# A change to a kernel

A Trainium2 kernel in raw Bass. Each change is traced through the code before it is run; then its result is given, and at the end why.

## The inputs

From the reference program:

~~~python
kernel_name = 'mk_xattn_ffn_d1_seqx_r4_00b82a'
~~~

The reference program's inputs, by name, type and shape:

~~~text
x: float32 [8, 100, 512]
ctx_2048: float32 [8, 361, 512]
L0_xattn_Wq: float32 [512, 512]
L0_xattn_Wk: float32 [512, 512]
L0_xattn_Wv: float32 [512, 512]
L0_ffn_gate_w: float32 [16, 512]
L0_ffn_w_gate: float32 [16, 352, 512]
L0_ffn_w_up: float32 [16, 352, 512]
L0_ffn_w_down: float32 [16, 512, 352]
~~~

## The kernel

This version passes the check below. Parts that the changes do not touch are left out, as marked.

~~~python
from contextlib import ExitStack
import concourse.bass as bass
from concourse import mybir
F32 = mybir.dt.float32
F32R = mybir.dt.float32r
F16 = mybir.dt.float16
ALU = mybir.AluOpType
ACT = mybir.ActivationFunctionType
AX = mybir.AxisListType
P = 128
LN_EPS = 1e-5
RMS_EPS = 1e-6
TOP_K = 6
def xattn_moe_program(nc, x, ctx_t, w_kvq, gate_t, w_moe, eye, out_t):
    B, N, D = x.shape
    _, _, KT, M = ctx_t.shape
    E = gate_t.shape[2]
    TILES = w_moe.shape[0]
    FE = TILES * P // E
    H = 32
    HD = D // H
    HV = HD + 1
    T = B * N
    NH = T // 2
    MT = [(0, P), (P, P), (2 * P, M - 2 * P)]
    PAIRS = H // 2
    HG = 4
    GH = H // HG
    UNITS = HG * len(MT)
    KQ = 4
    TR = 9
    PER = 11
    EPER = PER * P // FE
    ITER = TILES // PER
    assert PER * P == EPER * FE and ITER * PER == TILES and D == KT * P and T == 2 * NH
    GROUPS = [(0, 4), (4, 8), (8, 11)]
    HSLOT = [0, 1, 2, 3, 4, 5, 6, 7, 1, 2, 3]
    WR = 4
    CASES = [(0, 0), (0, 1), (1, 0)]
    scratch = nc.dram_tensor("combine_scratch", (E, T), F32, kind="Internal").ap()
    with ExitStack() as ctx:
        def sem(name):
            return ctx.enter_context(nc.semaphore(name))
        def tensors(stack):
            return (lambda name, shape, dt=F32: stack.enter_context(nc.sbuf_tensor(name, shape, dt)),
                    lambda name, shape, dt=F32: stack.enter_context(nc.psum_tensor(name, shape, dt)))
        staging = ExitStack()
        sb, _ = tensors(staging)
        w_raw = sb("w_raw", [P, 3, KT, D])
        staging.close()
        sb, _ = tensors(ctx)
        y_sum = sb("y_sum", [P, KT, T])
        h_parts = [sb("h_hi", [P, KT, T], F32R), sb("h_lo", [P, KT, T], F32R)]
        id32 = sb("id32", [P, P])
        id16 = sb("id16", [P, P], F16)
        gate_w = sb("gate_w", [P, KT, E])
        cw = sb("cw", [N, E])
        cw_t = sb("cw_t", [E, T])
        minus_half = sb("minus_half", [P, H])
        rms_eps = sb("rms_eps", [P, H])
        ln_eps = sb("ln_eps", [P, 1])
        carrier = sb("carrier", [1, 1])
        att = ExitStack()
        sb, ps = tensors(att)
        w_parts = [sb("w_hi", [P, 3, KT, D], F32R), sb("w_lo", [P, 3, KT, D], F32R)]
        c_raw = sb("c_raw", [P, KT, M])
        c_parts = [sb("c_hi", [P, KT, M], F32R), sb("c_lo", [P, KT, M], F32R)]
        xin = sb("xin", [N, D])
        xres = sb("xres", [N, D])
        xn = sb("xn", [N, D])
        xt = sb("xt", [P, KT, N])
        x_parts = [sb("xt_hi", [P, KT, N], F32R), sb("xt_lo", [P, KT, N], F32R)]
        stats_x, mv_x, rstd_xb = sb("stats_x", [N, 6]), sb("mv_x", [N, 2]), sb("rstd_xb", [N, 2])
        stats_h, mv_h, rstd_hb = sb("stats_h", [N, 6]), sb("mv_h", [N, 2]), sb("rstd_hb", [N, 2])
        sq = sb("sq", [P, D])
        ss = sb("ss", [P, 2, H])
        ms = sb("ms", [P, H])
        rinv = sb("rinv", [P, 2, H])
        kn = sb("kn", [P, D])
        stack4 = [sb(f"stack4_{i}", [P, H, 4, HD], F16) for i in range(2)]
        k_t = [sb(f"k_t{i}", [P, PAIRS, M], F16) for i in range(2)]
        q_blk = [sb(f"q_blk{i}", [P, PAIRS, 2 * N], F16) for i in range(2)]
        v_ext = [sb(f"v_ext{i}", [P, 3, H, HV]) for i in range(2)]
        probs = [sb(f"probs{i}", [P, GH * N]) for i in range(2)]
        o_inv = sb("o_inv", [N, 2, GH])
        x1 = [sb(f"x1_{i}", [N, D]) for i in range(2)]
        hn = sb("hn", [N, D])
        ht = sb("ht", [P, KT, N])
        lg = sb("lg", [N, E])
# ... lines 90 to 102 left out
        sb, ps = tensors(ctx)
# ... lines 104 to 113 left out
        y_bank = ps("y_bank", [P, 4, 512])
        eye_in, gate_in = sem("eye_in"), sem("gate_in")
        w_in = [sem(f"w_in{i}") for i in range(3)]
        ctx_in, x_in, xres_in = sem("ctx_in"), sem("x_in"), sem("xres_in")
        consts = sem("consts")
        id16_made = sem("id16_made")
        w_hi_made, w_lo_made = sem("w_hi_made"), sem("w_lo_made")
        c_hi_made, c_lo_made = sem("c_hi_made"), sem("c_lo_made")
        bn_x, var_x, rstd_x, xn_made = sem("bn_x"), sem("var_x"), sem("rstd_x"), sem("xn_made")
        xt_made, x_hi_made, x_lo_made = sem("xt_made"), sem("x_hi_made"), sem("x_lo_made")
        kq_done, v_done = sem("kq_done"), sem("v_done")
        sq_made, ss_made, ms_made, rinv_made = sem("sq_made"), sem("ss_made"), sem("ms_made"), sem("rinv_made")
        kn_made, p_hi_made, p_lo_made = sem("kn_made"), sem("p_hi_made"), sem("p_lo_made")
        v_copied = sem("v_copied")
        tr_done, tr_used = sem("tr_done"), sem("tr_used")
        scores_done, probs_made, pv_done, o_normed = sem("scores_done"), sem("probs_made"), sem("pv_done"), sem("o_normed")
        o_inv_made, x1_made = sem("o_inv_made"), sem("x1_made")
        bn_h, var_h, rstd_h, hn_made = sem("bn_h"), sem("var_h"), sem("rstd_h"), sem("hn_made")
        ht_done, ht_made, h_hi_made, h_lo_made = sem("ht_done"), sem("ht_made"), sem("h_hi_made"), sem("h_lo_made")
        x1t_done, x1t_made = sem("x1t_done"), sem("x1t_made")
        lg_done, lg_made, negm_made, pexp_made = sem("lg_done"), sem("lg_made"), sem("negm_made"), sem("pexp_made")
        gate_step, cw_made, cwt_done, cwt_made = sem("gate_step"), sem("cw_made"), sem("cwt_done"), sem("cwt_made")
        rest_made = sem("rest_made")
        scratch_written = sem("scratch_written")
        raw_in = [sem(f"raw_in{i}") for i in range(WR)]
        cwb_in = [sem(f"cwb_in{i}") for i in range(EPER)]
        gu_hi_made, gu_lo_made, dn_hi_made, dn_lo_made = sem("gu_hi_made"), sem("gu_lo_made"), sem("dn_hi_made"), sem("dn_lo_made")
        g_done, u_done = sem("g_done"), sem("u_done")
        silu_made, gu_mult, af_made, a_hi_made, a_lo_made = sem("silu_made"), sem("gu_mult"), sem("af_made"), sem("a_hi_made"), sem("a_lo_made")
        y_done, y_added, out_written = sem("y_done"), sem("y_added"), sem("out_written")
        block = ctx.enter_context(nc.Block())
        def wait(eng, semaphore, value):
            if not isinstance(value, int) or value > 0:
                eng.wait_ge(semaphore, value)
        def carry_wait():
            nc.vector.memset(carrier[:, :], 0.0)
        def batches(eng, one):
            one(None, 1, 0, None)
            one(0, 0, 1, None)
            with eng.Fori(0, (B - 2) // 2) as i:
                one(i * 2 + 1, 1, i * 2 + 2, i * 2)
                one(i * 2 + 2, 0, i * 2 + 3, i * 2 + 1)
            one(B - 1, 1, None, B - 2)
        def hidden_tiles(eng, one, group):
            def round_(i, more):
                for p in range(1, PER):
                    one(i, p)
                    if p == 4:
                        group(i, 0)
                    if p == 8:
                        group(i, 1)
                if more:
                    one(i + 1, 0)
                group(i, 2)
# ... lines 168 to 171 left out
        ITEM = [(0, MT[0][1]), (0, MT[1][1]), (2, N), (0, MT[2][1])]
        LAST_TR = [2, 5, 7, 9]
        def parts_free(n, item):
            return TR * n + LAST_TR[item - 2] - (TR if item < 2 else 0)
        def slot_user(p):
            return p - WR if p >= WR else max(q for q in range(PER) if q % WR == p % WR) - PER
        def loads(i, p):
            return i * len([q for q in range(PER) if q % WR == p % WR]) + p // WR + 1
        def cw_segments(p):
            cuts = {0, P} | {e * FE - p * P for e in range(EPER) if 0 < e * FE - p * P < P}
            if 32 in cuts:
                cuts.add(64)
            cuts = sorted(cuts)
            return [(a, b, (p * P + a) // FE) for a, b in zip(cuts, cuts[1:])]
        @block.sync
        def _(sp):
            sp.dma_start(c_raw[:, :, :], ctx_t[0]).then_inc(ctx_in, 16)
            for j in range(3):
                sp.dma_start(w_raw[:, j, :, :], w_kvq[:, j, :, :]).then_inc(w_in[j], 16)
            sp.dma_start(id32[:, :], eye).then_inc(eye_in, 16)
            sp.dma_start(xin[:, :], x[0]).then_inc(x_in, 16)
            sp.dma_start(gate_w[:, :, :], gate_t).then_inc(gate_in, 16)
            with sp.Fori(1, B) as n:
                sp.wait_ge(c_hi_made, n)
                sp.wait_ge(c_lo_made, n)
                sp.dma_start(c_raw[:, :, :], ctx_t[bass.ds(n, 1)].rearrange("o p k m -> (o p) k m")).then_inc(ctx_in, 16)
                sp.wait_ge(xn_made, n)
                sp.dma_start(xin[:, :], x[bass.ds(n, 1)].rearrange("o t d -> (o t) d")).then_inc(x_in, 16)
            sp.wait_ge(kq_done, KQ * B)
            sp.wait_ge(v_done, 3 * B)
            for t in range(WR):
                sp.dma_start(raw[t][:, :], w_moe[t]).then_inc(raw_in[t], 16)
            sp.wait_ge(cwt_made, B)
            sp.dma_start(scratch, cw_t[:, :]).then_inc(scratch_written, 16)
            sp.wait_ge(scratch_written, 16)
            for e in range(EPER):
                sp.dma_start(cw_b[e][:, :], scratch[e].partition_broadcast(P)).then_inc(cwb_in[e], 16)
            def load_round(i, last):
                for q in range(PER - WR if last else PER):
                    p = (q + WR) % PER
                    j = i + (q + WR) // PER
                    user = slot_user(p) + PER * j
                    sp.wait_ge(dn_hi_made, user + 1)
                    sp.wait_ge(dn_lo_made, user + 1)
                    sp.dma_start(raw[p % WR][:, :], w_moe[bass.ds(i * PER + (q + WR), 1)].rearrange("o p n -> (o p) n"))\
                      .then_inc(raw_in[p % WR], 16)
                    for e in range(EPER):
                        last_tile = ((e + 1) * FE - 1) // P
                        if q == min(last_tile + 1, PER - 1) and not last:
                            sp.wait_ge(af_made, (i * PER + last_tile + 1) * 2)
                            sp.dma_start(cw_b[e][:, :], scratch[bass.ds(i * EPER + (EPER + e), 1)]
                                         .rearrange("o t -> (o t)").partition_broadcast(P)).then_inc(cwb_in[e], 16)
            with sp.Fori(0, ITER - 1) as i:
                load_round(i, False)
            load_round(ITER - 1, True)
            for idx in range(2 * KT):
                dt, half = idx // 2, idx % 2
                sp.wait_ge(y_added, 3 * 2 * KT * ITER - 2 * KT + idx + 1)
                sp.dma_start(out_t[dt, :, half * NH:(half + 1) * NH], y_sum[:, dt, half * NH:(half + 1) * NH])\
                  .then_inc(out_written, 16)
            sp.wait_ge(out_written, 16 * 2 * KT)
        @block.gpsimd
        def _(pool):
            pool.dma_start(xres[:, :], x[0]).then_inc(xres_in, 16)
            nc.gpsimd.memset(minus_half[:, :], -0.5).then_inc(consts, 1)
            nc.gpsimd.memset(rms_eps[:, :], RMS_EPS).then_inc(consts, 1)
            nc.gpsimd.memset(ln_eps[:, :], LN_EPS).then_inc(consts, 1)
            for i in range(2):
                nc.gpsimd.memset(q_blk[i][:, :, :], 0.0).then_inc(consts, 1)
                nc.gpsimd.memset(v_ext[i][:, :, :, :], 1.0).then_inc(consts, 1)
            nc.gpsimd.memset(sc_ext[:, E:E + 1], -1.0).then_inc(consts, 1)
            nc.gpsimd.memset(sc_ext[:, E + 1:E + 2], -2.0).then_inc(consts, 1)
            nc.gpsimd.memset(top_s[:, TOP_K:TOP_K + 1], -1.0).then_inc(consts, 1)
            nc.gpsimd.memset(top_s[:, TOP_K + 1:8], -2.0).then_inc(consts, 1)
            pool.wait_ge(consts, 3)
            def norm_scale(n, i):
                rows = ITEM[i][1]
                pool.wait_ge(ss_made, KQ * n + (i + 1))
                nc.gpsimd.tensor_tensor(ms[0:rows, :], ss[0:rows, i % 2, :], rms_eps[0:rows, :], ALU.add).then_inc(ms_made, 1)
                pool.wait_ge(ms_made, KQ * n + (i + 1))
                wait(pool, kn_made, KQ * n + (i - 1))
                nc.gpsimd.tensor_tensor(rinv[0:rows, i % 2, :], ms[0:rows, :], minus_half[0:rows, :],
                                        ALU.pow).then_inc(rinv_made, 1)
            def layer_scale(t, mv, out, var_made, stat_made, scale_made):
                pool.wait_ge(stat_made, (t + 1) * 2)
                nc.gpsimd.tensor_tensor(out[:, 0:1], mv[:, 1:2], ln_eps[0:N, :], ALU.add).then_inc(var_made, 1)
                pool.wait_ge(var_made, t + 1)
                nc.gpsimd.tensor_tensor(out[:, 1:2], out[:, 0:1], minus_half[0:N, 0:1], ALU.pow).then_inc(scale_made, 1)
            def one(b, par, n, c):
                if c is not None:
                    layer_scale(c, mv_h, rstd_hb, var_h, bn_h, rstd_h)
                    pool.wait_ge(x1_made, c + 1)
                    nc.gpsimd.dma_start(xres[:, :], x[bass.ds(c + 1, 1)].rearrange("o t d -> (o t) d")).then_inc(xres_in, 16)
                if n is not None:
                    norm_scale(n, 0)
                    layer_scale(n, mv_x, rstd_xb, var_x, bn_x, rstd_x)
                    for i in (1, 2, 3):
                        norm_scale(n, i)
            batches(pool, one)
            layer_scale(B - 1, mv_h, rstd_hb, var_h, bn_h, rstd_h)
        @block.scalar
        def _(act):
            def split_w(j):
                act.wait_ge(w_in[j], 16)
                nc.scalar.activation(w_parts[0][:, j, :, :], w_raw[:, j, :, :], ACT.Copy).then_inc(w_hi_made, 1)
            def exps(b, j):
                rows = MT[j % 3][1]
                act.wait_ge(scores_done, b * UNITS + (j + 1))
                wait(act, pv_done, b * UNITS + (j - 1))
                nc.scalar.activation(probs[j % 2][0:rows, :].rearrange("p (a t) -> p a t", a=2),
                                     s_bank[0:rows, :, 0:4 * N], ACT.Exp, scale=float(HD) ** -0.5).then_inc(probs_made, 1)
            def squares(n, i):
                rows = ITEM[i][1]
                act.wait_ge(kq_done, KQ * n + (i + 1))
                wait(act, ss_made, KQ * n + i)
                nc.scalar.activation(sq[0:rows, :], kq_bank[0:rows, i % 2, :], ACT.Square,
                                     scale=float(HD) ** -0.5).then_inc(sq_made, 1)
            def part_hi(n, i):
                step, rows = ITEM[i]
                act.wait_ge(kn_made, KQ * n + (i + 1))
                wait(act, tr_done, parts_free(n, i))
                src = kn[0:rows, :].rearrange("p (h d) -> p h d", d=HD).unsqueeze(2).broadcast_to([rows, H, 2, HD])
                dst = stack4[i % 2][0:rows, :, 0:4:2, :] if step else stack4[i % 2][0:rows, :, 0:2, :]
                nc.scalar.activation(dst, src, ACT.Copy).then_inc(p_hi_made, 1)
            def copy_v(n, mt, par):
                rows = MT[mt][1]
                act.wait_ge(v_done, n * 3 + (mt + 1))
                wait(act, pv_done, (n - 1) * UNITS)
                if isinstance(n, int):
                    act.wait_ge(consts, 7)
                nc.scalar.activation(v_ext[par][0:rows, mt, :, 0:HD], v_bank[0:rows, :].rearrange("p (h d) -> p h d", d=HD),
                                     ACT.Copy).then_inc(v_copied, 1)
            def q_block(n, r, par):
                act.wait_ge(tr_done, n * TR + (6 + r))
                wait(act, scores_done, (n - 1) * UNITS)
                src = tr_bank[:, :].rearrange("p (a t) -> p a t", a=8)
                for h in range(2):
                    last = nc.scalar.activation(q_blk[par][64 * h:64 * h + 64, 8 * r:8 * r + 8, h * N:(h + 1) * N],
                                                src[64 * h:64 * h + 64, :, 0:N], ACT.Copy)
                last.then_inc(tr_used, 1)
            def one(b, par, n, c):
                q = 1 - par
                for j in range(UNITS):
                    if b is not None:
                        exps(b, j)
                    if n is not None:
                        if j == 0:
                            if isinstance(n, int) and n == 0:
                                split_w(0)
                            act.wait_ge(ctx_in, (n + 1) * 16)
                            wait(act, kq_done, n * KQ)
                            wait(act, v_done, n * 3)
                            nc.scalar.activation(c_parts[0][:, :, :], c_raw[:, :, :], ACT.Copy).then_inc(c_hi_made, 1)
                            if isinstance(n, int) and n == 0:
                                split_w(1)
                        if j == 1:
                            squares(n, 0)
                        if j == 2:
                            part_hi(n, 0)
                            copy_v(n, 0, q)
                            if isinstance(n, int) and n == 0:
                                split_w(2)
                        if j == 3:
                            squares(n, 1)
                        if j == 4:
                            part_hi(n, 1)
                            copy_v(n, 1, q)
                            act.wait_ge(xt_made, n + 1)
                            wait(act, kq_done, n * KQ - 1)
                            nc.scalar.activation(x_parts[0][:, :, :], xt[:, :, :], ACT.Copy).then_inc(x_hi_made, 1)
                        if j == 5:
                            squares(n, 2)
                        if j == 6:
                            part_hi(n, 2)
                            squares(n, 3)
                        if j == 7:
                            part_hi(n, 3)
                            copy_v(n, 2, q)
                            q_block(n, 0, q)
                        if j == 8:
                            q_block(n, 1, q)
                    if c is not None:
                        tail(c, j)
            def tail(c, j):
                if j == 4:
                    act.wait_ge(ht_made, c + 1)
                    nc.scalar.activation(h_parts[0][:, :, bass.ds(c * N, N)], ht[:, :, :], ACT.Copy).then_inc(h_hi_made, 1)
                if j == 7:
                    act.wait_ge(negm_made, c + 1)
                    nc.scalar.activation(pexp[:, :], lg[:, :], ACT.Exp, bias=neg_m[:, :],
                                         accum_out=pinv[:, 0:1]).then_inc(pexp_made, 1)
            batches(act, one)
            def split_gu(i, p):
                act.wait_ge(raw_in[p % WR], loads(i, p) * 16)
                nc.scalar.activation(gu_parts[p % WR][0][:, :, :, :].rearrange("p a k f -> p (a k f)"),
                                     raw[p % WR][:, 0:2 * D], ACT.Copy).then_inc(gu_hi_made, 1)
            split_gu(0, 0)
            split_gu(0, 1)
            for j in range(UNITS):
                tail(B - 1, j)
            act.wait_ge(cw_made, B)
            def silu(t, half):
                act.wait_ge(g_done, t * 2 + (half + 1))
                wait(act, gu_mult, t * 2 + (half - 1))
                nc.scalar.activation(act_g[half][:, :], g_bank[:, half, 0:NH], ACT.Silu).then_inc(silu_made, 1)
            def tile(i, p):
                t = i * PER + p
                if p + 2 < PER or not isinstance(i, int) or i < ITER - 1:
                    split_gu(i + (p + 2) // PER, (p + 2) % PER)
                for half in range(2):
                    silu(t, half)
                    act.wait_ge(af_made, t * 2 + (half + 1))
                    nc.scalar.activation(a_parts[HSLOT[p]][0][:, half * NH:(half + 1) * NH], act_f[half][:, :],
                                         ACT.Copy).then_inc(a_hi_made, 1)
                nc.scalar.activation(dn_parts[HSLOT[p]][0][:, :], raw[p % WR][:, 2 * D:3 * D], ACT.Copy).then_inc(dn_hi_made, 1)
            hidden_tiles(act, tile, lambda i, g: None)
        @block.vector
        def _(dve):
            def split_w(j):
                dve.wait_ge(w_hi_made, j + 1)
                nc.vector.tensor_tensor(w_parts[1][:, j, :, :], w_raw[:, j, :, :], w_parts[0][:, j, :, :].bitcast(F32),
                                        ALU.subtract).then_inc(w_lo_made, 1)
            def sums(n, i):
                rows = ITEM[i][1]
                dve.wait_ge(sq_made, KQ * n + (i + 1))
                wait(dve, ms_made, KQ * n + (i - 1))
                nc.vector.tensor_reduce(ss[0:rows, i % 2, :], sq[0:rows, :].rearrange("p (h d) -> p h d", d=HD),
                                        AX.X, ALU.add).then_inc(ss_made, 1)
            def normed(n, i):
                step, rows = ITEM[i]
                dve.wait_ge(rinv_made, KQ * n + (i + 1))
                wait(dve, p_hi_made, KQ * n + i)
                scale = rinv[0:rows, i % 2, :].unsqueeze(2).broadcast_to([rows, H, HD])
                nc.vector.tensor_tensor(kn[0:rows, :].rearrange("p (h d) -> p h d", d=HD),
                                        kq_bank[0:rows, i % 2, :].rearrange("p (h d) -> p h d", d=HD),
                                        scale, ALU.mult).then_inc(kn_made, 1)
                dve.wait_ge(p_hi_made, KQ * n + (i + 1))
                src = kn[0:rows, :].rearrange("p (h d) -> p h d", d=HD).unsqueeze(2).broadcast_to([rows, H, 2, HD])
                hi = stack4[i % 2][0:rows, :, 0:4:2, :] if step else stack4[i % 2][0:rows, :, 0:2, :]
                lo = stack4[i % 2][0:rows, :, 1:4:2, :] if step else stack4[i % 2][0:rows, :, 2:4, :]
                nc.vector.tensor_tensor(lo, src, hi, ALU.subtract).then_inc(p_lo_made, 1)
            def k_block(n, mt, r, par, which):
                r0, rows = MT[mt]
                dve.wait_ge(tr_done, n * TR + which)
                wait(dve, scores_done, (n - 1) * UNITS)
                nc.vector.tensor_copy(k_t[par][:, 8 * r:8 * r + 8, r0:r0 + rows],
                                      tr_bank[:, :].rearrange("p (a t) -> p a t", a=8)[:, :, 0:rows]).then_inc(tr_used, 1)
            def o_norm(b, g, par):
                dve.wait_ge(pv_done, b * UNITS + 3 * (g + 1))
                acc = o_bank[0:N, g % 2, 0:GH * HV].rearrange("p (h v) -> p h v", v=HV)
                wait(dve, o_normed, b * HG + (g - 1))
                nc.vector.reciprocal(o_inv[:, g % 2, :].unsqueeze(2), acc[:, :, HD:HV]).then_inc(o_inv_made, 1)
                dve.wait_ge(o_inv_made, b * HG + (g + 1))
                nc.vector.tensor_tensor(x1[par][:, g * GH * HD:(g + 1) * GH * HD].rearrange("p (h d) -> p h d", d=HD),
                                        acc[:, :, 0:HD], o_inv[:, g % 2, :].unsqueeze(2).broadcast_to([N, GH, HD]),
                                        ALU.mult).then_inc(o_normed, 1)
            def layer_stats(t, src, stats, mv, made):
                nc.vector.bn_stats(stats[:, :], src).then_inc(made, 1)
                dve.wait_ge(made, t * 2 + 1)
                carry_wait()
                nc.vector.bn_aggr(mv[:, :], stats[:, :]).then_inc(made, 1)
            def one(b, par, n, c):
                q = 1 - par
                for j in range(UNITS):
                    if c is not None and j < 3:
                        tail(c, j, q)
                    if b is not None and j in (4, 7, 10):
                        o_norm(b, j // 3 - 1, par)
                    if n is not None:
                        prepare(n, j, q)
                    if c is not None and j >= 3:
                        tail(c, j, q)
            def prepare(n, j, q):
                if j == 0:
                    if isinstance(n, int) and n == 0:
                        split_w(0)
                    dve.wait_ge(c_hi_made, n + 1)
                    nc.vector.tensor_tensor(c_parts[1][:, :, :], c_raw[:, :, :], c_parts[0][:, :, :].bitcast(F32),
                                            ALU.subtract).then_inc(c_lo_made, 1)
                    if isinstance(n, int) and n == 0:
                        split_w(1)
                if j == 1:
                    sums(n, 0)
                    dve.wait_ge(x_in, (n + 1) * 16)
                    layer_stats(n, xin[:, :], stats_x, mv_x, bn_x)
                if j == 2:
                    normed(n, 0)
                    dve.wait_ge(rstd_x, n + 1)
                    wait(dve, tr_done, (n - 1) * TR + 3)
                    nc.vector.tensor_scalar(xn[:, :], xin[:, :], mv_x[:, 0:1], rstd_xb[:, 1:2],
                                            ALU.subtract, ALU.mult).then_inc(xn_made, 1)
                    if isinstance(n, int) and n == 0:
                        split_w(2)
                        dve.wait_ge(eye_in, 16)
                        nc.vector.tensor_copy(id16[:, :], id32[:, :]).then_inc(id16_made, 1)
                if j == 3:
                    k_block(n, 0, 0, q, 1)
                    sums(n, 1)
                if j == 4:
                    normed(n, 1)
                    k_block(n, 0, 1, q, 2)
                    dve.wait_ge(tr_done, n * TR + 3)
                    wait(dve, x_hi_made, n)
                    nc.vector.tensor_copy(xt[:, :, :].rearrange("p k t -> p (k t)"),
                                          tr_bank[:, :].bitcast(F32)[:, 0:KT * N]).then_inc(xt_made, 1)
# ... lines 477 to 492 left out
            def tail(c, j, par):
                if j == 0:
                    o_norm(c, 3, par)
                    dve.wait_ge(xres_in, (c + 1) * 16)
                    dve.wait_ge(o_normed, (c + 1) * HG)
                    nc.vector.tensor_tensor(x1[par][:, :], x1[par][:, :], xres[:, :], ALU.add).then_inc(x1_made, 1)
                    dve.wait_ge(x1_made, c + 1)
                    layer_stats(c, x1[par][:, :], stats_h, mv_h, bn_h)
                if j == 1:
                    dve.wait_ge(rstd_h, c + 1)
                    nc.vector.tensor_scalar(hn[:, :], x1[par][:, :], mv_h[:, 0:1], rstd_hb[:, 1:2],
                                            ALU.subtract, ALU.mult).then_inc(hn_made, 1)
                if j == 3:
                    dve.wait_ge(ht_done, c + 1)
                    nc.vector.tensor_copy(ht[:, :, :].rearrange("p k t -> p (k t)"), v_bank[:, 0:KT * N]).then_inc(ht_made, 1)
                if j == 4:
                    dve.wait_ge(h_hi_made, c + 1)
                    nc.vector.tensor_tensor(h_parts[1][:, :, bass.ds(c * N, N)], ht[:, :, :],
                                            h_parts[0][:, :, bass.ds(c * N, N)].bitcast(F32), ALU.subtract).then_inc(h_lo_made, 1)
                if j == 5:
                    dve.wait_ge(x1t_done, c + 1)
                    nc.vector.tensor_copy(y_sum[:, :, bass.ds(c * N, N)],
                                          v_bank[:, 0:KT * N].rearrange("p (k t) -> p k t", k=KT)).then_inc(x1t_made, 1)
                if j == 6:
                    dve.wait_ge(lg_done, c + 1)
                    nc.vector.tensor_copy(lg[:, :], v_bank[0:N, 0:E]).then_inc(lg_made, 1)
                    dve.wait_ge(lg_made, c + 1)
                    carry_wait()
                    nc.vector.max(top_l[:, :], lg[:, :]).then_inc(gate_step, 1)
                    dve.wait_ge(gate_step, c * 5 + 1)
                    nc.vector.tensor_scalar(neg_m[:, :], top_l[:, 0:1], -1.0, None, ALU.mult).then_inc(negm_made, 1)
                if j == 7:
                    dve.wait_ge(pexp_made, c + 1)
                    nc.vector.reciprocal(pinv[:, 1:2], pinv[:, 0:1]).then_inc(gate_step, 1)
                    dve.wait_ge(gate_step, c * 5 + 2)
                    nc.vector.tensor_scalar(sc_ext[:, 0:E], pexp[:, :], pinv[:, 1:2], None, ALU.mult).then_inc(gate_step, 1)
                    dve.wait_ge(gate_step, c * 5 + 3)
                    dve.wait_ge(consts, 11)
                    carry_wait()
                    nc.vector.max(top_l[:, :], sc_ext[:, 0:E]).then_inc(gate_step, 1)
                    dve.wait_ge(gate_step, c * 5 + 4)
                    nc.vector.tensor_copy(top_s[:, 0:TOP_K], top_l[:, 0:TOP_K]).then_inc(gate_step, 1)
                    dve.wait_ge(gate_step, c * 5 + 5)
                    carry_wait()
                    nc.vector.match_replace(rest[:, :], top_s[:, :], sc_ext[:, :], 0.0).then_inc(rest_made, 1)
                    dve.wait_ge(rest_made, c + 1)
                    nc.vector.tensor_tensor(cw[:, :], sc_ext[:, 0:E], rest[:, 0:E], ALU.subtract).then_inc(cw_made, 1)
                if j == 8:
                    dve.wait_ge(cwt_done, c + 1)
                    nc.vector.tensor_copy(cw_t[:, bass.ds(c * N, N)], v_bank[0:E, 0:N]).then_inc(cwt_made, 1)
            batches(dve, one)
            def split_gu(i, p):
                dve.wait_ge(gu_hi_made, i * PER + (p + 1))
                nc.vector.tensor_tensor(gu_parts[p % WR][1][:, :, :, :].rearrange("p a k f -> p (a k f)"), raw[p % WR][:, 0:2 * D],
                                        gu_parts[p % WR][0][:, :, :, :].rearrange("p a k f -> p (a k f)").bitcast(F32),
                                        ALU.subtract).then_inc(gu_lo_made, 1)
# ... lines 549 to 552 left out
            def tile(i, p):
# ... lines 554 to 556 left out
                for half in range(2):
# ... lines 558 to 560 left out
                    dve.wait_ge(u_done, k)
                    nc.vector.tensor_tensor(act_u[half][:, :], act_g[half][:, :], u_bank[:, half, 0:NH], ALU.mult).then_inc(gu_mult, 1)
                    dve.wait_ge(gu_mult, k)
                    wait(dve, a_hi_made, k - 2)
                    segments = cw_segments(p)
                    for n, (r0, r1, e) in enumerate(segments):
# ... lines 567 to 577 left out
            def add_group(i, g):
                for idx in range(2 * KT):
                    dt, half = idx // 2, idx % 2
                    k = i * (6 * KT) + (2 * KT * g + idx + 1)
                    dve.wait_ge(y_done, k)
                    y = y_sum[:, dt, half * NH:(half + 1) * NH]
                    nc.vector.tensor_tensor(y, y, y_bank[:, idx % 4, 0:NH], ALU.add).then_inc(y_added, 1)
            hidden_tiles(dve, tile, add_group)
        @block.tensor
        def _(pe):
            def project(out, rows, lhs, w, col):
                for k in range(KT):
                    for s, (a, b) in enumerate(CASES):
                        last = nc.tensor.matmul(out, lhs[a][:, k, col:col + rows], w_parts[b][:, w, k, :],
                                                start=(k == 0 and s == 0), stop=(k == KT - 1 and s == 2))
                return last
            def project_k(n, mt, i):
                if mt == 0:
                    pe.wait_ge(c_hi_made, n + 1)
                    pe.wait_ge(c_lo_made, n + 1)
                    pe.wait_ge(w_lo_made, 1)
                wait(pe, kn_made, KQ * n + (i - 1))
                project(kq_bank[0:MT[mt][1], i % 2, :], MT[mt][1], c_parts, 0, MT[mt][0]).then_inc(kq_done, 1)
            def project_q(n):
                pe.wait_ge(x_hi_made, n + 1)
                pe.wait_ge(x_lo_made, n + 1)
                pe.wait_ge(w_lo_made, 3)
                wait(pe, kn_made, KQ * n + 1)
                project(kq_bank[0:N, 0, :], N, x_parts, 2, 0).then_inc(kq_done, 1)
            def project_v(n, mt):
                pe.wait_ge(w_lo_made, 2)
                project(v_bank[0:MT[mt][1], :], MT[mt][1], c_parts, 1, MT[mt][0]).then_inc(v_done, 1)
            def bank_free(n, which):
                wait(pe, tr_used, n * (TR - 1) + (which if which < 3 else which - 1))
                wait(pe, xt_made, n + (1 if which >= 3 else 0))
            def stack_transposes(n, i, r, which):
                rows = ITEM[i][1]
                pe.wait_ge(id16_made, 1)
                pe.wait_ge(p_lo_made, KQ * n + (i + 1))
                bank_free(n, which)
                for a in range(8):
                    pair = stack4[i % 2][0:rows, 2 * (8 * r + a):2 * (8 * r + a) + 2, :, :].rearrange("p h s d -> p (h s d)")
                    last = nc.tensor.transpose(tr_bank[:, a * P:a * P + rows], pair, id16[0:rows, 0:rows])
                last.then_inc(tr_done, 1)
            def scores(b, j, par):
                g, mt = j // 3, j % 3
                r0, rows = MT[mt]
                wait(pe, probs_made, b * UNITS + j)
                if j == 0:
                    pe.wait_ge(tr_used, (b + 1) * (TR - 1))
                    pe.wait_ge(xt_made, b + 1)
                for a in range(4):
                    last = nc.tensor.matmul(s_bank[0:rows, a // 2, (a % 2) * 2 * N:(a % 2 + 1) * 2 * N],
                                            k_t[par][:, 4 * g + a, r0:r0 + rows], q_blk[par][:, 4 * g + a, :],
                                            start=True, stop=True)
                last.then_inc(scores_done, 1)
            def values(b, j, par):
                g, mt = j // 3, j % 3
                rows = MT[mt][1]
# ... lines 637 to 639 left out
                if mt == 0:
                    wait(pe, o_normed, b * HG + (g - 1))
                for h in range(GH):
                    last = nc.tensor.matmul(o_bank[0:N, g % 2, h * HV:(h + 1) * HV], probs[j % 2][0:rows, h * N:(h + 1) * N],
                                            v_ext[par][0:rows, mt, g * GH + h, :], start=(mt == 0 and h == 0), stop=(mt == 2),
                                            skip_group_check=True)
                last.then_inc(pv_done, 1)
            def one(b, par, n, c):
                q = 1 - par
                for j in range(UNITS):
# ... lines 650 to 653 left out
                    if n is not None:
                        if j == 1:
                            project_k(n, 0, 0)
                        if j == 2:
                            wait(pe, v_copied, n * 3)
                            if c is not None:
                                pe.wait_ge(x1_made, c + 1)
# ... lines 661 to 667 left out
                    if n is not None:
                        if j == 4:
# ... lines 670 to 674 left out
                            project_v(n, 1)
                            pe.wait_ge(xn_made, n + 1)
                            bank_free(n, 2)
                            for k in range(KT):
# ... lines 679 to 705 left out
                    if b is not None and j > 0:
                        values(b, j - 1, par)
            def tail_early(c, j, par):
                if j == 3:
                    pe.wait_ge(hn_made, c + 1)
                    pe.wait_ge(eye_in, 16)
                    for k in range(KT):
                        last = nc.tensor.transpose(v_bank[:, k * N:(k + 1) * N], hn[:, k * P:(k + 1) * P], id32[0:N, 0:N])
                    last.then_inc(ht_done, 1)
            def tail_late(c, j, par):
                if j == 5:
                    pe.wait_ge(ht_made, c + 1)
                    for k in range(KT):
                        last = nc.tensor.transpose(v_bank[:, k * N:(k + 1) * N], x1[par][:, k * P:(k + 1) * P], id32[0:N, 0:N])
                    last.then_inc(x1t_done, 1)
                if j == 6:
                    pe.wait_ge(x1t_made, c + 1)
                    pe.wait_ge(gate_in, 16)
                    for k in range(KT):
                        last = nc.tensor.matmul(v_bank[0:N, 0:E], ht[:, k, :], gate_w[:, k, :], start=(k == 0), stop=(k == KT - 1))
                    last.then_inc(lg_done, 1)
            def tail_last(c, j):
                if j == 8:
                    pe.wait_ge(lg_made, c + 1)
                    pe.wait_ge(cw_made, c + 1)
                    nc.tensor.transpose(v_bank[0:E, 0:N], cw[:, :], id32[0:N, 0:N]).then_inc(cwt_done, 1)
# ... lines 732 to 738 left out
            def gate_up(i, p, half):
                t = i * PER + p
                pe.wait_ge(gu_lo_made, t + 1)
                w = gu_parts[p % WR]
                for s, (bank, freed, done) in enumerate(((g_bank, silu_made, g_done), (u_bank, gu_mult, u_done))):
                    wait(pe, freed, t * 2 + (half - 1))
                    for k in range(KT):
                        for m, (a, b) in enumerate(CASES):
                            last = nc.tensor.matmul(bank[:, half, 0:NH], w[a][:, s, k, :], h_parts[b][:, k, half * NH:(half + 1) * NH],
                                                    start=(k == 0 and m == 0), stop=(k == KT - 1 and m == 2))
                    last.then_inc(done, 1)
            def tile(i, p):
                gate_up(i, p, 0)
                if isinstance(i, int) and i == 0 and p == 0:
                    tail_last(B - 1, 8)
                gate_up(i, p, 1)
# ... lines 755 to 770 left out
def kernel(x, ctx_2048, L0_xattn_Wq, L0_xattn_Wk, L0_xattn_Wv, L0_ffn_gate_w, L0_ffn_w_gate, L0_ffn_w_up, L0_ffn_w_down):
# ... lines 772 to 774 left out
    B, N, D = x.shape
    M = ctx_2048.shape[1]
    E, F, _ = L0_ffn_w_gate.shape
    KT, TILES = D // P, E * F // P
    def k_major(w):
        return np.asarray(w).T.reshape(KT, P, -1).transpose(1, 0, 2)
# ... lines 781 to 783 left out
    def hidden_major(w):
        return np.asarray(w).reshape(TILES, P, KT, P).transpose(0, 3, 2, 1).reshape(TILES, P, KT * P)
# ... lines 786 to 793 left out
    aps = [nc.dram_tensor(name, a.shape, mybir.dt.from_np(a.dtype), kind="ExternalInput").ap() for name, a in ins.items()]
    out = nc.dram_tensor("out_t", (KT, P, B * N), F32, kind="ExternalOutput").ap()
# ... lines 796 to 799 left out
~~~

## The check

Each version is built for the chip and then run in the instruction-level simulator with its race detector on. The run must end, and the outputs must be finite and agree with the reference within bounds. A version can fail by a data race, a semaphore race, a deadlock, NaN or inf, wrong values, a read of memory that it has not written, or a refusal by the build. The simulator fills memory that was never written with NaN and refuses most reads of bytes that still belong to an earlier tile. The race detector takes semaphore waits and drains, with what follows from them, as order. Queue order serves between TensorE's matmuls and transposes, except in the row-tile case below; on another engine it does not order a compute instruction's write after an earlier compute instruction's read, whatever the distance. It also counts as data races, when nothing orders them, two engines on one PSUM bank and 32-partition quadrant, reads included; two matmuls from different row tiles of one tiling mode into one bank and quadrant; and two Pool instructions in which different Q7 cores both read or both write the same 16 partitions, the cores being counted from each operand's start partition. A wait on an engine's compute instruction covers its earlier compute instructions. Most reads of SBUF or PSUM bytes last written under another tensor's name are refused, padding included.

## Change 1, to the kernel above

~~~diff
--- before.py
+++ after.py
@@ -56,8 +56,7 @@
         gate_w = sb("gate_w", [P, KT, E])
         cw = sb("cw", [N, E])
         cw_t = sb("cw_t", [E, T])
-        minus_half = sb("minus_half", [P, H])
-        rms_eps = sb("rms_eps", [P, H])
+        rms_eps = sb("rms_eps", [P, 1])
         ln_eps = sb("ln_eps", [P, 1])
         carrier = sb("carrier", [1, 1])
         att = ExitStack()
@@ -70,11 +69,12 @@
         xn = sb("xn", [N, D])
         xt = sb("xt", [P, KT, N])
         x_parts = [sb("xt_hi", [P, KT, N], F32R), sb("xt_lo", [P, KT, N], F32R)]
-        stats_x, mv_x, rstd_xb = sb("stats_x", [N, 6]), sb("mv_x", [N, 2]), sb("rstd_xb", [N, 2])
-        stats_h, mv_h, rstd_hb = sb("stats_h", [N, 6]), sb("mv_h", [N, 2]), sb("rstd_hb", [N, 2])
+        stats_x, mv_x, sc_x = sb("stats_x", [N, 6]), sb("mv_x", [N, 2]), sb("sc_x", [N, 5])
+        stats_h, mv_h, sc_h = sb("stats_h", [N, 6]), sb("mv_h", [N, 2]), sb("sc_h", [N, 5])
         sq = sb("sq", [P, D])
         ss = sb("ss", [P, 2, H])
-        ms = sb("ms", [P, H])
+        ln_k, rs_k = sb("ln_k", [P, H]), sb("rs_k", [P, H])
+        nt_k, nu_k = sb("nt_k", [P, H]), sb("nu_k", [P, H])
         rinv = sb("rinv", [P, 2, H])
         kn = sb("kn", [P, D])
         stack4 = [sb(f"stack4_{i}", [P, H, 4, HD], F16) for i in range(2)]
@@ -119,21 +119,22 @@
         id16_made = sem("id16_made")
         w_hi_made, w_lo_made = sem("w_hi_made"), sem("w_lo_made")
         c_hi_made, c_lo_made = sem("c_hi_made"), sem("c_lo_made")
-        bn_x, var_x, rstd_x, xn_made = sem("bn_x"), sem("var_x"), sem("rstd_x"), sem("xn_made")
+        bn_x, ln_x, rs_x, newton_x, xn_made = sem("bn_x"), sem("ln_x"), sem("rs_x"), sem("newton_x"), sem("xn_made")
         xt_made, x_hi_made, x_lo_made = sem("xt_made"), sem("x_hi_made"), sem("x_lo_made")
         kq_done, v_done = sem("kq_done"), sem("v_done")
-        sq_made, ss_made, ms_made, rinv_made = sem("sq_made"), sem("ss_made"), sem("ms_made"), sem("rinv_made")
+        sq_made, ss_made, ln_made, rs_made = sem("sq_made"), sem("ss_made"), sem("ln_made"), sem("rs_made")
+        newton_k, rinv_made = sem("newton_k"), sem("rinv_made")
         kn_made, p_hi_made, p_lo_made = sem("kn_made"), sem("p_hi_made"), sem("p_lo_made")
         v_copied = sem("v_copied")
         tr_done, tr_used = sem("tr_done"), sem("tr_used")
         scores_done, probs_made, pv_done, o_normed = sem("scores_done"), sem("probs_made"), sem("pv_done"), sem("o_normed")
         o_inv_made, x1_made = sem("o_inv_made"), sem("x1_made")
-        bn_h, var_h, rstd_h, hn_made = sem("bn_h"), sem("var_h"), sem("rstd_h"), sem("hn_made")
+        bn_h, ln_h, rs_h, newton_h, hn_made = sem("bn_h"), sem("ln_h"), sem("rs_h"), sem("newton_h"), sem("hn_made")
         ht_done, ht_made, h_hi_made, h_lo_made = sem("ht_done"), sem("ht_made"), sem("h_hi_made"), sem("h_lo_made")
         x1t_done, x1t_made = sem("x1t_done"), sem("x1t_made")
         lg_done, lg_made, negm_made, pexp_made = sem("lg_done"), sem("lg_made"), sem("negm_made"), sem("pexp_made")
         gate_step, cw_made, cwt_done, cwt_made = sem("gate_step"), sem("cw_made"), sem("cwt_done"), sem("cwt_made")
-        rest_made = sem("rest_made")
+        rest_made, sc_x_made, sc_h_made = sem("rest_made"), sem("sc_x_made"), sem("sc_h_made")
         scratch_written = sem("scratch_written")
         raw_in = [sem(f"raw_in{i}") for i in range(WR)]
         cwb_in = [sem(f"cwb_in{i}") for i in range(EPER)]
@@ -233,7 +234,6 @@
         @block.gpsimd
         def _(pool):
             pool.dma_start(xres[:, :], x[0]).then_inc(xres_in, 16)
-            nc.gpsimd.memset(minus_half[:, :], -0.5).then_inc(consts, 1)
             nc.gpsimd.memset(rms_eps[:, :], RMS_EPS).then_inc(consts, 1)
             nc.gpsimd.memset(ln_eps[:, :], LN_EPS).then_inc(consts, 1)
             for i in range(2):
@@ -243,32 +243,11 @@
             nc.gpsimd.memset(sc_ext[:, E + 1:E + 2], -2.0).then_inc(consts, 1)
             nc.gpsimd.memset(top_s[:, TOP_K:TOP_K + 1], -1.0).then_inc(consts, 1)
             nc.gpsimd.memset(top_s[:, TOP_K + 1:8], -2.0).then_inc(consts, 1)
-            pool.wait_ge(consts, 3)
-            def norm_scale(n, i):
-                rows = ITEM[i][1]
-                pool.wait_ge(ss_made, KQ * n + (i + 1))
-                nc.gpsimd.tensor_tensor(ms[0:rows, :], ss[0:rows, i % 2, :], rms_eps[0:rows, :], ALU.add).then_inc(ms_made, 1)
-                pool.wait_ge(ms_made, KQ * n + (i + 1))
-                wait(pool, kn_made, KQ * n + (i - 1))
-                nc.gpsimd.tensor_tensor(rinv[0:rows, i % 2, :], ms[0:rows, :], minus_half[0:rows, :],
-                                        ALU.pow).then_inc(rinv_made, 1)
-            def layer_scale(t, mv, out, var_made, stat_made, scale_made):
-                pool.wait_ge(stat_made, (t + 1) * 2)
-                nc.gpsimd.tensor_tensor(out[:, 0:1], mv[:, 1:2], ln_eps[0:N, :], ALU.add).then_inc(var_made, 1)
-                pool.wait_ge(var_made, t + 1)
-                nc.gpsimd.tensor_tensor(out[:, 1:2], out[:, 0:1], minus_half[0:N, 0:1], ALU.pow).then_inc(scale_made, 1)
             def one(b, par, n, c):
                 if c is not None:
-                    layer_scale(c, mv_h, rstd_hb, var_h, bn_h, rstd_h)
                     pool.wait_ge(x1_made, c + 1)
                     nc.gpsimd.dma_start(xres[:, :], x[bass.ds(c + 1, 1)].rearrange("o t d -> (o t) d")).then_inc(xres_in, 16)
-                if n is not None:
-                    norm_scale(n, 0)
-                    layer_scale(n, mv_x, rstd_xb, var_x, bn_x, rstd_x)
-                    for i in (1, 2, 3):
-                        norm_scale(n, i)
             batches(pool, one)
-            layer_scale(B - 1, mv_h, rstd_hb, var_h, bn_h, rstd_h)
         @block.scalar
         def _(act):
             def split_w(j):
@@ -286,6 +265,18 @@
                 wait(act, ss_made, KQ * n + i)
                 nc.scalar.activation(sq[0:rows, :], kq_bank[0:rows, i % 2, :], ACT.Square,
                                      scale=float(HD) ** -0.5).then_inc(sq_made, 1)
+            def rsqrt_guess(src, eps, ln_out, rs_out, ready, need, ln_sem, rs_sem, t):
+                act.wait_ge(ready, need)
+                nc.scalar.activation(ln_out, src, ACT.Ln, bias=eps).then_inc(ln_sem, 1)
+                act.wait_ge(ln_sem, t)
+                nc.scalar.activation(rs_out, ln_out, ACT.Exp, scale=-0.5).then_inc(rs_sem, 1)
+            def norm_guess(n, i):
+                rows = ITEM[i][1]
+                t = KQ * n + (i + 1)
+                rsqrt_guess(ss[0:rows, i % 2, :], rms_eps[0:rows, :], ln_k[0:rows, :], rs_k[0:rows, :],
+                            ss_made, t, ln_made, rs_made, t)
+            def layer_guess(t, mv, sc, bn, ln_sem, rs_sem):
+                rsqrt_guess(mv[:, 1:2], ln_eps[0:N, :], sc[:, 0:1], sc[:, 1:2], bn, (t + 1) * 2, ln_sem, rs_sem, t + 1)
             def part_hi(n, i):
                 step, rows = ITEM[i]
                 act.wait_ge(kn_made, KQ * n + (i + 1))
@@ -298,7 +289,7 @@
                 act.wait_ge(v_done, n * 3 + (mt + 1))
                 wait(act, pv_done, (n - 1) * UNITS)
                 if isinstance(n, int):
-                    act.wait_ge(consts, 7)
+                    act.wait_ge(consts, 6)
                 nc.scalar.activation(v_ext[par][0:rows, mt, :, 0:HD], v_bank[0:rows, :].rearrange("p (h d) -> p h d", d=HD),
                                      ACT.Copy).then_inc(v_copied, 1)
             def q_block(n, r, par):
@@ -314,6 +305,8 @@
                 for j in range(UNITS):
                     if b is not None:
                         exps(b, j)
+                    if c is not None and j == 0:
+                        layer_guess(c, mv_h, sc_h, bn_h, ln_h, rs_h)
                     if n is not None:
                         if j == 0:
                             if isinstance(n, int) and n == 0:
@@ -326,6 +319,8 @@
                                 split_w(1)
                         if j == 1:
                             squares(n, 0)
+                            norm_guess(n, 0)
+                            layer_guess(n, mv_x, sc_x, bn_x, ln_x, rs_x)
                         if j == 2:
                             part_hi(n, 0)
                             copy_v(n, 0, q)
@@ -333,6 +328,7 @@
                                 split_w(2)
                         if j == 3:
                             squares(n, 1)
+                            norm_guess(n, 1)
                         if j == 4:
                             part_hi(n, 1)
                             copy_v(n, 1, q)
@@ -341,9 +337,11 @@
                             nc.scalar.activation(x_parts[0][:, :, :], xt[:, :, :], ACT.Copy).then_inc(x_hi_made, 1)
                         if j == 5:
                             squares(n, 2)
+                            norm_guess(n, 2)
                         if j == 6:
                             part_hi(n, 2)
                             squares(n, 3)
+                            norm_guess(n, 3)
                         if j == 7:
                             part_hi(n, 3)
                             copy_v(n, 2, q)
@@ -367,6 +365,7 @@
                                      raw[p % WR][:, 0:2 * D], ACT.Copy).then_inc(gu_hi_made, 1)
             split_gu(0, 0)
             split_gu(0, 1)
+            layer_guess(B - 1, mv_h, sc_h, bn_h, ln_h, rs_h)
             for j in range(UNITS):
                 tail(B - 1, j)
             act.wait_ge(cw_made, B)
@@ -394,11 +393,24 @@
             def sums(n, i):
                 rows = ITEM[i][1]
                 dve.wait_ge(sq_made, KQ * n + (i + 1))
-                wait(dve, ms_made, KQ * n + (i - 1))
+                wait(dve, newton_k, 2 * (KQ * n + (i - 1)))
                 nc.vector.tensor_reduce(ss[0:rows, i % 2, :], sq[0:rows, :].rearrange("p (h d) -> p h d", d=HD),
                                         AX.X, ALU.add).then_inc(ss_made, 1)
+            def newton(src, eps, y, t1, t2, out, steps, done, t):
+                nc.vector.scalar_tensor_tensor(t1, src, eps, y, ALU.add, ALU.mult).then_inc(steps, 1)
+                dve.wait_ge(steps, t * 2 + 1)
+                nc.vector.scalar_tensor_tensor(t2, t1, -0.5, y, ALU.mult, ALU.mult).then_inc(steps, 1)
+                dve.wait_ge(steps, t * 2 + 2)
+                nc.vector.scalar_tensor_tensor(out, t2, 1.5, y, ALU.add, ALU.mult).then_inc(done, 1)
+            def layer_newton(t, mv, sc, rs_sem, steps, done):
+                dve.wait_ge(rs_sem, t + 1)
+                newton(mv[:, 1:2], LN_EPS, sc[:, 1:2], sc[:, 2:3], sc[:, 3:4], sc[:, 4:5], steps, done, t)
+                dve.wait_ge(done, t + 1)
             def normed(n, i):
                 step, rows = ITEM[i]
+                dve.wait_ge(rs_made, KQ * n + (i + 1))
+                newton(ss[0:rows, i % 2, :], RMS_EPS, rs_k[0:rows, :], nt_k[0:rows, :], nu_k[0:rows, :],
+                       rinv[0:rows, i % 2, :], newton_k, rinv_made, KQ * n + i)
                 dve.wait_ge(rinv_made, KQ * n + (i + 1))
                 wait(dve, p_hi_made, KQ * n + i)
                 scale = rinv[0:rows, i % 2, :].unsqueeze(2).broadcast_to([rows, H, HD])
@@ -456,9 +468,9 @@
                     layer_stats(n, xin[:, :], stats_x, mv_x, bn_x)
                 if j == 2:
                     normed(n, 0)
-                    dve.wait_ge(rstd_x, n + 1)
+                    layer_newton(n, mv_x, sc_x, rs_x, newton_x, sc_x_made)
                     wait(dve, tr_done, (n - 1) * TR + 3)
-                    nc.vector.tensor_scalar(xn[:, :], xin[:, :], mv_x[:, 0:1], rstd_xb[:, 1:2],
+                    nc.vector.tensor_scalar(xn[:, :], xin[:, :], mv_x[:, 0:1], sc_x[:, 4:5],
                                             ALU.subtract, ALU.mult).then_inc(xn_made, 1)
                     if isinstance(n, int) and n == 0:
                         split_w(2)
@@ -499,8 +511,8 @@
                     dve.wait_ge(x1_made, c + 1)
                     layer_stats(c, x1[par][:, :], stats_h, mv_h, bn_h)
                 if j == 1:
-                    dve.wait_ge(rstd_h, c + 1)
-                    nc.vector.tensor_scalar(hn[:, :], x1[par][:, :], mv_h[:, 0:1], rstd_hb[:, 1:2],
+                    layer_newton(c, mv_h, sc_h, rs_h, newton_h, sc_h_made)
+                    nc.vector.tensor_scalar(hn[:, :], x1[par][:, :], mv_h[:, 0:1], sc_h[:, 4:5],
                                             ALU.subtract, ALU.mult).then_inc(hn_made, 1)
                 if j == 3:
                     dve.wait_ge(ht_done, c + 1)
@@ -527,7 +539,7 @@
                     dve.wait_ge(gate_step, c * 5 + 2)
                     nc.vector.tensor_scalar(sc_ext[:, 0:E], pexp[:, :], pinv[:, 1:2], None, ALU.mult).then_inc(gate_step, 1)
                     dve.wait_ge(gate_step, c * 5 + 3)
-                    dve.wait_ge(consts, 11)
+                    dve.wait_ge(consts, 10)
                     carry_wait()
                     nc.vector.max(top_l[:, :], sc_ext[:, 0:E]).then_inc(gate_step, 1)
                     dve.wait_ge(gate_step, c * 5 + 4)
~~~

### Trace

1. Hunks in order.
 - Buffers: `minus_half` goes and `rms_eps` shrinks to [P, 1]. `rstd_xb`/`rstd_h b` pairs become `sc_x`/`sc_h` [N, 5]. `ms` becomes `ln_k`, `rs_k`, `nt_k`, `nu_k`, each [P, H].
 - Semaphores: `var_*`, `rstd_*`, `ms_made` go; `ln_*`, `rs_*`, `newton_*`, `sc_*_made` come.
 - Pool: one memset, `pool.wait_ge(consts, 3)`, `norm_scale` and `layer_scale` are removed; the `xres` reload stays.
 - ACT: `rsqrt_guess`, `norm_guess`, `layer_guess` are added and called at j = 0, 1, 3, 5, 6 and in the last tail. The `consts` threshold goes from 7 to 6.
 - DVE: `sums` waits on `newton_k`; `newton` and `layer_newton` are added; `normed`, `xn` and `hn` use them. The `consts` threshold goes from 11 to 10.

2. Space. Per partition, 128 + 124 + 128 bytes go, and 4 × 128 + 2 × 12 bytes come, so growth is about 156 bytes before padding. Several allocations are left out, so no total is formed.

3. Counts of `consts`. The Pool order is now rms_eps 1, ln_eps 2, q_blk0 3, v_ext0 4, q_blk1 5, v_ext1 6, sc_ext 7 and 8, top_s 9 and 10. Value 6 covers both `q_blk` and both `v_ext`; value 10 covers everything. One engine makes all the increments, so neither wait can be met by an ambiguous set. Both thresholds are right.

4. Waits lost with the removed Pool block: `consts >= 3`, `ss_made`, `ms_made`, `kn_made`, `bn_x`, `bn_h`, `var_*`. Question: who now orders the readers of `rms_eps` and `ln_eps` after their memsets? Formerly Pool itself read them behind `pool.wait_ge(consts, 3)`. Now ACT reads them as `bias=eps` in `nc.scalar.activation(ln_out, src, ACT.Ln, bias=eps)`, whose only wait is `act.wait_ge(ready, need)`.

5. First trip on ACT, `one(None, 1, 0, None)`, j = 0: `split_w(0)` waits `w_in[0]`, the copy into c_hi waits `ctx_in`, `split_w(1)` waits `w_in[1]`. j = 1: `squares(0, 0)` waits `kq_done >= 1`; `norm_guess(0, 0)` waits `ss_made >= 1` and reads `rms_eps[0:128, :]`; `layer_guess(0, ...)` waits `bn_x >= 2` and reads `ln_eps`. The first ACT wait on `consts` is `act.wait_ge(consts, 6)` inside `copy_v(0, 0, q)` at j = 2, after both reads.

6. Does some semaphore already carry the order? `ss_made` = 1 comes from DVE `sums(0, 0)`, which waits `sq_made >= 1` from ACT. DVE before it waits `c_hi_made` and `w_hi_made`; `split_w(2)` follows at j = 2. The only DVE wait on `consts` printed is `dve.wait_ge(consts, 10)` in `tail` j = 7, which first runs with c = 0. `kq_done` = 1 comes from PE `project_k(0, 0, 0)`, whose printed waits are `c_hi_made`, `c_lo_made`, `w_lo_made`. `bn_x` = 2 needs `x_in` 16, raised by the SP DMA of `xin`, which has no earlier wait. Pool's `xres` DMA raises `xres_in`, but it is issued before the memsets and first awaited in `tail` j = 0.
 No printed chain runs from the memsets to ACT's j = 1. Some lines of PE's `one` (650 to 653) and part of `prepare` are left out. The printed j = 1 branch in `prepare` is complete, and PE's lines are not guessed at; both visible `consts` thresholds were renumbered and no other one appears in the diff.

7. Does time help? The memsets are a few tiny Pool instructions at the start, while ACT gets to j = 1 after large DMAs and matmuls, so the bytes most likely hold 1e-6 and 1e-5 by then, and NaN is unlikely. The Trainium skill's overview says engines run in parallel and synchronize only through semaphores, so elapsed time is not order. Between Pool and ACT the detector takes only waits and drains, with what follows from them. The write by Pool and the read by ACT of `rms_eps` are therefore unordered.

8. Newton arithmetic: t1 = (s + eps)·y, t2 = −0.5·t1·y, out = (t2 + 1.5)·y, the usual step for 1/√(s + eps). The start is exp(−0.5·ln(s + eps)). `sq` already carries the 1/HD factor, since its scale HD^−0.5 is squared, so `ss` is a mean. The values agree with the removed pow.

9. Reuse of `ss`, `ln_k`, `rs_k`. `sums(n, i)` waits `newton_k >= 2(4n + i − 1)`; for n = 0, i = 2 that is 2, both steps of item 0. Step 1 is the last DVE reader of `ss`, and ACT's Ln precedes `rs_made`, which DVE awaited. `norm_guess(0, 1)` at j = 3 rewrites `rs_k` while `newton` step 3 of item 0 reads it: `part_hi(0, 0)` at j = 2 waited `kn_made >= 1`, which follows DVE's wait on `rinv_made >= 1`. For items 1, 2 and 3 `part_hi` stands at j = 4, 6 and 7, each before the next guess. Exp's read of `ln_k` is covered through `rs_made` likewise.

10. DVE neighbours. Each dependent `scalar_tensor_tensor` has a wait between: `steps` 2t + 1, 2t + 2, then `rinv_made` or `sc_*_made`. The SBUF inputs all start at partition 0, so there is no quadrant mismatch. The immediates and the [P, 1] bias are legal forms.

11. Deadlock. On ACT, c at j = 0 needs `bn_h` 2(c + 1). DVE runs `tail(c, 0)` before `prepare(n, 0)`, so it does not need ACT's later c_hi copy. It needs the last `pv_done` of c, whose probabilities were made in ACT's previous batch; PE's issuing lines are left out. At j = 1 ACT waits `ss_made`, then `bn_x`; DVE makes them in that order, after `tail(c, 1)`, which needs only `rs_h` from j = 0. At j = 3 `norm_guess(n, 1)` waits for `sums` behind `k_block`, which needs PE's first transpose; ACT has by then made `probs_made` 12b + 4. No cycle shows in the printed lines; DVE's `prepare` is partly left out.

12. Layer buffers. `sc_x[:, 0:1]` for n + 1 is written after `bn_x` 2(n + 2), which DVE raises after its wait on `sc_x_made` n + 1. The same holds for `sc_h`. `mv_x` is overwritten only after `x_in`, which SP gates on `xn_made`. These are ordered.

13. Weighing. One fault stands on every schedule: ACT's first Ln reads `rms_eps`, and then `ln_eps`, with no wait linking it to Pool's memsets; the `consts` wait comes one slot later. The race check should report it at the first batch, ahead of any value comparison. The remaining doubt is a left-out PE wait that would carry the order. The forecast is a data race.

Verdict before the run: it fails with a data race (chance of passing: 5 in 100).

### Result

The version failed with a data race.

~~~text
RaceCondition: Single-core race (core 0)
READ(rms_eps) without proper synchronization with prior op WRITE(rms_eps) which is Pool instruction #6, but this READ is only synchronized with Pool instructions through #4.
Prior Instruction I-299 :  PL Memset out=[dt.float32@rms_eps_set:[[1, 128], [1, 1]]] mode=Const constant=897988541  update:S[consts]++1
Current Instruction I-347 : ACT Activation wait:S[ss_made]>=1 out=[dt.float32@ln_k_set:[[32, 128], [1, 32]]] in=[dt.float32@ss_set:[[64, 128], [1, 32]], dt.float32@rms_eps_set:[[1, 128], [1, 1]], 1, 0] func=ActivationFunctionType.Ln  update:S[ln_made]++1
~~~

## Trying a fix

Steps 4 to 7 found this fault: ACT's I-347 reads `rms_eps` behind `ss_made` >= 1 only, synchronized with Pool through #4, while the memset is #6. `ln_eps` lies equally open. ACT must wait for `consts` 2 once, ahead of `batches(act, one)`, which covers both.

~~~diff
--- before.py
+++ after.py
@@ -359,4 +359,5 @@
                     nc.scalar.activation(pexp[:, :], lg[:, :], ACT.Exp, bias=neg_m[:, :],
                                          accum_out=pinv[:, 0:1]).then_inc(pexp_made, 1)
+            act.wait_ge(consts, 2)
             batches(act, one)
             def split_gu(i, p):
~~~

The first two `consts` increments belong to `rms_eps` and `ln_eps`, so every later Ln on ACT follows both memsets. Pool waits for nothing before them, so no deadlock arises, and its later increments come from the same engine, as with the threshold 6. No space is added. The remaining risk is a hidden fault: a cycle through left-out PE or DVE lines, or values from the Ln and Exp start. The printed reuse chains hold, so passing is likely. Chance of passing: 87 in 100.

The patched version passed the check.

The run confirms that one wait closes the race and that no deadlock, second race or wrong value follows in simulation; the patched version was not run on a chip. The patch cures the fault: ACT waits once for both bias constants before its first Ln. It gives up only the freedom of ACT's first work to start before those two memsets, and keeps the whole change. The same wait inside `rsqrt_guess` would also serve.

## Why change 1 failed

The deciding rule is the Trainium skill's overview: engines run in parallel and synchronize only through semaphores. Before the change Pool read `rms_eps` and `ln_eps` itself, behind its own `pool.wait_ge(consts, 3)`; that wait left together with the reader.

A chip is exposed to the same missing order; the memsets stand early in Pool's stream, so a stale bias there is possible rather than shown (not run).

The trace in hindsight. The forecast was right, by the right cause. Steps 4 to 6 decided it, and step 3's count of `consts` holds and gives the threshold 2 that the repair uses.

One misprint stands in step 1: `rstd_h b` should read `rstd_hb`; nothing rests on the slip. Step 6 says that no `consts` threshold besides the two renumbered ones appears in the diff; the removed `pool.wait_ge(consts, 3)`, which step 4 names, appears there too.

Step 6's doubt, a left-out PE wait that would carry the order, is settled by the reported race. The `ln_eps` read named in steps 5 and 13 lacks the same wait, though the message does not name it; the wait at 2 covers it. Step 11 rested partly on left-out lines; the patched version shows no deadlock in simulation, and its pass also bears out the values that step 8 expected, within the check's bounds.

To carry over. When a change moves the reading of a constant to another engine, check that its first read is ordered after the write, by a wait on the semaphore that the write raises or by another chain of waits that follows from the write, since the old reader's wait can disappear with the old reader.
